# A change to a kernel

A Trainium2 kernel in Tile. Each change is traced through the code before it is run; then its result is given, and at the end why.

## The inputs

From the reference program:

~~~python
kernel_name = 'mk_gnn_ffn_d4_gnn_r32_202eb6'
~~~

The reference program's inputs, by name, type and shape:

~~~text
x: float32 [3125, 256]
src: int32 [50000]
dst: int32 [50000]
L0_gnn_W: float32 [256, 256]
L0_gnn_att_src: float32 [4, 64]
L0_gnn_att_dst: float32 [4, 64]
L0_gnn_bias: float32 [256]
L0_ffn_router_w: float32 [8, 256]
L0_ffn_w1: float32 [8, 256, 256]
L0_ffn_b1: float32 [8, 256]
L0_ffn_w2: float32 [8, 256, 256]
L0_ffn_b2: float32 [8, 256]
L1_gnn_W1: float32 [256, 256]
L1_gnn_a1_src: float32 [4, 64]
L1_gnn_a1_dst: float32 [4, 64]
L1_gnn_W2: float32 [256, 256]
L1_gnn_a2_src: float32 [1, 256]
L1_gnn_a2_dst: float32 [1, 256]
L1_ffn_U_i: float32 [256, 256]
L1_ffn_V_i: float32 [256, 256]
L1_ffn_b_i: float32 [256]
L1_ffn_U_f: float32 [256, 256]
L1_ffn_V_f: float32 [256, 256]
L1_ffn_b_f: float32 [256]
L1_ffn_U_c: float32 [256, 256]
L1_ffn_V_c: float32 [256, 256]
L1_ffn_b_c: float32 [256]
L1_ffn_U_o: float32 [256, 256]
L1_ffn_V_o: float32 [256, 256]
L1_ffn_b_o: float32 [256]
L2_gnn_W1: float32 [256, 256]
L2_gnn_b1: float32 [256]
L2_gnn_W2: float32 [256, 256]
L2_gnn_b2: float32 [256]
L2_gnn_W3: float32 [256, 256]
L2_gnn_b3: float32 [256]
L2_ffn_Wr: float32 [256, 8]
L2_ffn_br: float32 [8]
L2_ffn_ln_g: float32 [8, 256]
L2_ffn_ln_b: float32 [8, 256]
L2_ffn_W1: float32 [8, 256, 1024]
L2_ffn_b1: float32 [8, 1024]
L2_ffn_W2: float32 [8, 1024, 256]
L2_ffn_b2: float32 [8, 256]
L3_gnn_W: float32 [256, 256]
L3_ffn_Wg: float32 [256, 8]
L3_ffn_bg: float32 [8]
L3_ffn_W1: float32 [8, 256, 512]
L3_ffn_b1: float32 [8, 512]
L3_ffn_W2: float32 [8, 512, 256]
L3_ffn_b2: float32 [8, 256]
~~~

## The kernel

This version passes the check below. Parts that the changes do not touch are left out, as marked.

~~~python
from contextlib import ExitStack, nullcontext
import concourse.bass as bass
import concourse.tile as tile
from concourse import mybir
from concourse.ap import dram_disjoint_views
from concourse._compat import with_exitstack
from concourse.masks import make_identity
F32 = mybir.dt.float32
I32 = mybir.dt.int32
BF16 = mybir.dt.bfloat16
FP16 = mybir.dt.float16
AF = mybir.ActivationFunctionType
ALU = mybir.AluOpType
AX = mybir.AxisListType
PSUM = bass.MemoryType.PSUM
DRAM = bass.MemoryType.DRAM
P = 128
N = 3125
NT = 25
NP = NT * P
LAST = N - (NT - 1) * P
D = 256
KD = D // P
NH, HC = 4, 64
E = 8
EP, ET = 125, 400
DUMP = NP * NP
GRP = 5
WIN, HALF = 16, 100
# ... lines 30 to 32 left out
GROUP, MANY = 32, 5
QUAD = P // GROUP
APART = 9
FIRST, SECOND, THIRD = 9, 12, 17
GROUPED = (NT - APART) * QUAD
# ... lines 38 to 40 left out
PAIR = 2
# ... lines 42 to 54 left out
EPS = 1e-5
# ... lines 56 to 59 left out
def even_spans(width, tiles=NT):
    count = -(-tiles // width)
    cuts = [-(-tiles * i // count) for i in range(count + 1)]
    return [(a, b - a) for a, b in zip(cuts, cuts[1:])]
class Net:
    def __init__(self, ctx, tc, w, out):
        self.tc, self.nc, self.w, self.out = tc, tc.nc, w, out
        nc = tc.nc
        const = ctx.enter_context(tc.tile_pool(name="const", bufs=1))
        dram = ctx.enter_context(tc.tile_pool(name="dram", bufs=1, space=DRAM))
# ... lines 70 to 74 left out
        self.expo = const.tile([P, NT], F32, name="expo")
# ... lines 76 to 86 left out
        self.after = const.tile([P, P], F32, name="after")
# ... lines 88 to 108 left out
        self.turned = dram.tile([GROUPED, MANY * P], BF16, name="turned")
# ... lines 110 to 134 left out
        first = counted("first", [P, E], [[EACH, E]], 0, 0)
        counted("place", [P, 1], [[0, 1]], 0, 1)
        rows = counted("rows2", [P, NT, 1], [[2 * P, NT], [0, 1]], 0, 2)
# ... lines 138 to 163 left out
    def pool(self, ctx, name, bufs, **kw):
        if "space" not in kw:
            kw["reuse_waits"] = "tile"
        return ctx.enter_context(self.tc.tile_pool(name=name, bufs=bufs, **kw))
    def load(self, pool, name, shape, rearrange=None, **kw):
        t = pool.tile(shape, F32, name=name)
        src = self.w[name]
        self.nc.sync.dma_start(t, src.rearrange(rearrange, **kw) if rearrange else src)
        return t
# ... lines 173 to 182 left out
        for t0 in range(0, NT - 1, 6):
# ... lines 184 to 196 left out
    def results_by_tile(self, ctx, each=3, ahead=4):
# ... lines 198 to 200 left out
        def load(t0):
            n = min(each, NT - t0)
            got = pool.tile([P, each, 2, D], F32, name="got")
            full = min(n, NT - 1 - t0)
            if full:
                nc.sync.dma_start(
                    got[:, :full],
                    self.results[2 * t0 * P : 2 * (t0 + full) * P, :].rearrange(
                        "(t p r) d -> p t r d", p=P, r=2
                    ),
                )
            if t0 + n == NT:
                nc.sync.dma_start(
                    got[:LAST, n - 1],
                    self.results[2 * (NT - 1) * P : 2 * N, :].rearrange("(p r) d -> p r d", r=2),
                )
            loaded.append(got)
        def add(t):
            while len(loaded) * each < min(t + each * ahead - each + 1, NT):
                load(len(loaded) * each)
# ... lines 221 to 228 left out
        for t0 in range(0, each * ahead, each):
            load(t0)
        return add
    def store_sums(self, t):
        self.nc.scalar.dma_start(self.sums[t * P : (t + 1) * P, :], self.x[:, t, :])
    def load_sums(self):
        for t0, n in spans(3):
            self.nc.sync.dma_start(
                self.x[:, t0 : t0 + n, :],
# ... lines 238 to 273 stand in the diff
            dst, src[:, t, :], mean, rstd, op0=ALU.subtract, op1=ALU.mult
        )
    def normed_by_scalar(self, dst, src, stats, t):
        mean, rstd, less = stats(t)
        self.nc.scalar.activation(dst, src[:, t, :], AF.Identity, scale=rstd, bias=less)
    def inverse_root(self, pool, to, var):
        nc, shape = self.nc, list(to.shape)
        sum_, half, square = [pool.tile(shape, F32, name=f"root{i}") for i in range(3)]
        nc.vector.tensor_scalar(sum_, var, EPS, None, op0=ALU.add)
        nc.vector.tensor_scalar(half, sum_, -0.5, None, op0=ALU.mult)
        nc.vector.tensor_scalar(
            to.bitcast(I32), sum_.bitcast(I32), -0.5, float(0x5F3759DF), op0=ALU.mult, op1=ALU.add
        )
        for i in range(3):
            nc.vector.tensor_mul(square, to, to)
            nc.vector.tensor_mul(square, square, half)
            nc.vector.scalar_tensor_tensor(to, square, 1.5, to, op0=ALU.add, op1=ALU.mult)
    def transposed(self, psum, dst, src):
        nc = self.nc
        pt = psum.tile([P, KD, P], F32, name="tp", padded_shape=[P, 512 // P, P])
        for k in range(KD):
            made = nc.tensor.transpose(pt[:, k, :], src[:, k * P : (k + 1) * P], self.ident)
        nc.scalar.copy(dst, pt)
        return made.ins
    def in_line(self, turn, use, ahead=2):
        for t in range(NT + ahead):
            if t < NT:
                ins = turn(t)
            if t >= ahead:
                with self.tc.issue_after(ins):
                    use(t - ahead)
    def product(self, ps, xt, wt):
        for k in range(KD):
            self.nc.tensor.matmul(ps, xt[:, k, :], wt[:, k, :], start=(k == 0), stop=(k == KD - 1))
    def edges_by_window(self, ctx, c, keep):
        nc = self.nc
        psum = self.pool(ctx, "tabps", 2, space=PSUM)
# ... lines 311 to 320 left out
        def number(name, pattern, rows=P, to=None, channel=0):
# ... lines 322 to 351 left out
        row = c.tile([HALF, 3], I32, name="row")
        first = c.tile([HALF, 3], F32, name="first")
# ... lines 354 to 365 left out
        for m, cut in ((HALF, slice(0, 2)), (GROUPED, slice(2, 3))):
# ... lines 367 to 370 left out
        nc.vector.tensor_scalar(first, first, 0.0, None, op0=ALU.max)
        nc.vector.tensor_copy(row, first)
        nc.vector.tensor_scalar(row, row, RUN.bit_length() - 1, None, op0=ALU.logical_shift_right)
        rows = c.tile([HALF, 3, MANY], I32, name="rows")
# ... lines 375 to 423 left out
        for of, to in ((source, self.from_), (rel, self.within)):
# ... lines 425 to 436 left out
        part = c.tile(sides, I32, name="part")
# ... lines 438 to 464 left out
        turned = []
# ... lines 466 to 537 left out
        for t0, n in spans(4):
# ... lines 539 to 553 left out
        few, two, some = 8, 2, 4
        block, end = 2 * P // WIN, NT * P // WIN
        now = {}
# ... lines 557 to 618 left out
            before = c.tile([P, P], F32, name="before")
# ... lines 620 to 656 left out
                    first = wk.tile([EP, block], F32, name="first")
# ... lines 658 to 672 left out
        psum = self.pool(ctx, "degpsum", 1, space=PSUM)
# ... lines 674 to 689 left out
        for t0 in range(0, ET, eight):
# ... lines 691 to 705 left out
    def table_columns(self, pool, t0, n, width, loops, few=GRP):
# ... lines 707 to 739 left out
    def attention_weights(self, pool, name, att, nh):
# ... lines 741 to 748 left out
        for i, a in enumerate(att):
            row = self.load_row(pool, a, D).rearrange("p (h c) -> p h c", h=nh)
# ... lines 751 to 787 left out
        for t0, n in spans(5):
# ... lines 789 to 807 left out
    def sweep(self, ctx, name, nh, psum, hv, target, begin, step, finish, apart):
# ... lines 809 to 815 left out
        chunks = even_spans(wide, apart.start)
        steps = 0
        q, rest = target_rows(*chunks[0]), apart.rest
        for i, (t0, n) in enumerate(chunks):
# ... lines 820 to 822 left out
            for s in range(NT):
                v = []
                for h in range(nh):
# ... lines 826 to 828 left out
                    nc.vector.scalar_tensor_tensor(
                        to, q[:, h, :w], hv[:, s, h, D // nh + 1 : D // nh + 2], cols[s],
                        op0=ALU.max, op1=ALU.mult,
                    )
                    v.append(to)
                step(acc, s, v)
                steps += n
                apart.upto(apart.share + (1 - apart.share) * steps / (apart.start * NT))
                for _ in range(apart.pace):
                    if rest and s > 0:
                        rest.pop(0)()
                if s == NT - 6 and i + 1 < len(chunks):
# ... lines 841 to 847 stand in the diff
        nc = self.nc
        nh = den.shape[-1]
        low = pool.tile([P, NT, nh], F32, name=name + "low")
        nc.vector.tensor_scalar(low, den, TINY, None, op0=ALU.is_gt)
        nc.vector.tensor_scalar(low, low, -1.0, 1.0, op0=ALU.mult, op1=ALU.add)
        nc.vector.tensor_mul(low, low, need.unsqueeze(2).to_broadcast([P, NT, nh]))
# ... lines 854 to 857 left out
        nc.vector.tensor_copy(self.flags[:, flag : flag + 1], pc[:1, :1])
    def attend4(self, ctx, name, psum, hv, target, loops, need, flag, done, rows, times,
                ready=None, ahead=None):
# ... lines 861 to 864 left out
        small, source = hv[:, :, :, HC], hv[:, :, :, HC + 1]
# ... lines 866 to 873 left out
        def step(acc, s, v):
            first, last, w = s == 0, s == NT - 1, v[0].shape[-1]
            made = None
            for h in (1, 0, 3, 2):
                r = h % 2 * HC
                with self.tc.issue_after(made) if made else nullcontext():
                    made = nc.tensor.matmul(
                        acc[h // 2][r : r + HC, :w], hv[:, s, h, :HC], v[h],
                        start=first, stop=last, tile_position=(0, r),
                    ).ins
# ... lines 884 to 906 left out
        def finish_apart(t, acc):
            inv = two.tile([P, 1, nh], F32, name="inv1")
            inverse(inv, acc[:, :, HC].unsqueeze(1), t, 1)
            pieces = numbers(t, acc[:, :, :HC], inv[:, 0, :])
            first = t - (t - apart.start) % PAIR
            if ready and (t == NT - 1 or t - first == PAIR - 1):
                apart.rest += ready(psum, first, t - first + 1)
            return pieces
        apart = GatheredAttention(self, ctx, name, psum, rows, target, times, finish_apart)
        if ahead:
            ahead(apart)
        accp = self.pool(ctx, name + "acc", 1, space=PSUM)
        def finish(t0, n, acc):
# ... lines 920 to 936 left out
            pieces = [sums]
            for j in range(n):
                more = []
                pieces.append(lambda j=j, more=more: more.extend(rows(j)))
                pieces += [lambda i=i, more=more: more[i]() if i < len(more) else None
                           for i in range(2)] if not loops else []
            for j in range(0, n if ready else 0, PAIR):
                pieces += ready(psum, t0 + j, min(PAIR, n - j))
# ... lines 945 to 951 stand in the diff
        accp = self.pool(ctx, name + "acc", 5, space=PSUM)
        target = self.prepare(one, psum, name, 1, hv, rows)
        dens = one.tile([P, NT, 1], F32, name=name + "dens")
        def begin(n):
            return [accp.tile([P, 512], F32, name="acc") for j in range(n)]
        def step(acc, s, v):
            for j, a in enumerate(acc):
                nc.tensor.matmul(
                    a[:, : D + 1], v[0][:, j * P : (j + 1) * P], hv[:, s, 0, : D + 1],
                    start=(s == 0), stop=(s == NT - 1),
                )
        def end(t, acc):
            den = dens[:, t, :]
            nc.vector.tensor_copy(den, acc[:, D : D + 1])
            inv = two.tile([P, 1], F32, name="inv")
# ... lines 967 to 977 stand in the diff
        self.sweep(ctx, name, 1, psum, hv, target, begin, step, finish, apart)
        self.missed(two, psum, name, dens, need, flag)
    def gnn0(self, experts):
        nc, x = self.nc, self.x
        with ExitStack() as ctx:
            c = self.pool(ctx, "g0const", 1)
            wk = self.pool(ctx, "g0work", 2)
            hv = c.tile([P, NT, NH, HC + 2], F32, name="g0hv")
# ... lines 986 to 988 left out
            with ExitStack() as edges_too, ExitStack() as early:
                with self.tc.using_default_side("right"):
# ... lines 991 to 993 left out
                wt = self.attention_weights(
                    pc, "L0_gnn_W", [f"L0_gnn_att_{side}" for side in ("src", "dst")], NH
# ... lines 996 to 999 left out
                psum = self.pool(early, "g0projps", 4, space=PSUM)
                z = pc.tile([P, ROW], F32, name="z")
                nc.vector.memset(z, 0.0)
                nc.sync.dma_start(self.results[2 * NP : 2 * NP + P, :], z[:, :D])
                nc.sync.dma_start(self.slots[0:P, :], z)
                stats = self.norm_stats(pc, x)
                xts = {}
                def turn(t):
                    xn = pw.tile([P, D], F32, name="xn")
                    self.normed(xn, x, stats, t)
                    xts[t] = pw.tile([P, KD, P], F32, name="xt")
                    xts["normed"] = nc.vector.scalar_tensor_tensor(
                        x[:, t, :], x[:, t, :], -1.0, xn, op0=ALU.add, op1=ALU.add
                    ).ins
                    return self.transposed(psum, xts[t], xn)
                self.in_line(turn, lambda t: self.values(psum, xts[t], wt, hv, t))
                self.edges_by_column(work, keep, xts["normed"], *edges)
                target = self.prepare(prep, psum, "g0a", NH, hv, self.scored[0])
                early.close()
                experts.begin(ctx)
                self.first_attention(experts, wk, hv, target, bias, keep, edges_too, loads)
    def first_attention(self, experts, wk, hv, target, bias, keep, edges, loads):
        nc, x = self.nc, self.x
        def done(t, num, inv):
            rows = wk.tile([P, NH, HC], F32, name="rows")
# ... lines 1025 to 1035 left out
        with ExitStack() as inner:
            psum = self.pool(inner, "g0aps", 3, space=PSUM)
            def ahead(apart):
                with ExitStack() as ctx, self.tc.using_default_side("right"):
                    windows = self.table(ctx, keep, psum)
                    for i, window in enumerate(windows):
                        window()
                        apart.share = 0.55 * (i + 1) / len(windows)
                        apart.upto(apart.share)
                        if apart.rest:
                            apart.rest.pop(0)()
                edges.close()
                for load in loads:
                    load()
            self.attend4(
                inner, "g0a", psum, hv, target, True, self.real, 1, done, self.scored[0],
# ... lines 1052 to 1058 stand in the diff
            need = c.tile([P, NT], F32, name="need")
            nc.vector.tensor_scalar(need, self.deg, 1.0, None, op0=ALU.is_gt)
            hv2 = c.tile([P, NT, 1, D + 2], F32, name="g1bhv")
            wt2 = self.attention_weights(
                c, "L1_gnn_W2", [f"L1_gnn_a2_{side}" for side in ("src", "dst")], 1
            )
            with ExitStack() as first:
# ... lines 1066 to 1068 left out
                with ExitStack() as inner, self.tc.using_default_side("right"):
                    pc = self.pool(inner, "g1proj", 1)
                    pw = self.pool(inner, "g1projwork", 4)
                    psum = self.pool(inner, "g1projps", 6, space=PSUM)
                    results = self.results_by_tile(inner)
                    wt = self.attention_weights(
                        pc, "L1_gnn_W1", [f"L1_gnn_a1_{side}" for side in ("src", "dst")], NH
                    )
                    stats = self.norm_stats(pc, x, ready=results)
                    xts = {}
                    def turn(t):
                        xn = pw.tile([P, D], F32, name="xn")
                        self.normed_by_scalar(xn, x, stats, t)
                        xts[t] = pw.tile([P, KD, P], F32, name="xt")
                        return self.transposed(psum, xts[t], xn)
                    self.in_line(turn, lambda t: self.values(psum, xts[t], wt, hv1, t))
                psum = self.pool(first, "g1aps", 3, space=PSUM)
                def between(t, num, inv):
                    rows = wk.tile([P, NH, HC], F32, name="rows")
# ... lines 1088 to 1091 left out
                    xt = wk.tile([P, KD, P], F32, name="ht")
                    return [
                        lambda: self.transposed(psum, xt, rows.rearrange("p h c -> p (h c)")),
                        lambda: self.values(psum, xt, wt2, hv2, t),
                    ]
                target = self.prepare(c1, psum, "g1a", NH, hv1, self.scored[1])
                self.attend4(
                    first, "g1a", psum, hv1, target, False, need, 2, between, self.scored[1],
                    (SECOND, 25.1, 16.0, 355.0, 1),
                )
            def done(t, num, inv):
                nc.vector.scalar_tensor_tensor(
                    x[:, t, :], num, inv, x[:, t, :], op0=ALU.mult, op1=ALU.add
# ... lines 1105 to 1114 stand in the diff
        self.product(ph[:, :D], xt, wt)
        vals = hv[:, t, :, 0:HC]
        nc.scalar.copy(vals, ph[:, :D].rearrange("p (h c) -> p h c", c=HC))
        a_src, a_src02, a_dst = scores
        for a, to in ((att[0], a_src), (att[1], a_dst)):
# ... lines 1120 to 1126 left out
    def attend(self, ctx, name, nh, loops, hv, scores, done):
# ... lines 1128 to 1134 left out
        accp = self.pool(ctx, name + "acc", 1, space=PSUM)
        psum = self.pool(ctx, name + "ps", 3, space=PSUM)
        for t0, n in spans(wide):
# ... lines 1138 to 1214 left out
                rows = two.tile([P, NH, HC], F32, name="rows")
# ... lines 1216 to 1219 left out
    def layer_tiles(self, pool, name, nh):
        hv = pool.tile([P, NT, NH, HC + 1], F32, name=name + "hv")
# ... lines 1222 to 1224 left out
    def gnn0_general(self):
        nc, x = self.nc, self.x
        with ExitStack() as ctx:
            c = self.pool(ctx, "gen_g0const", 1)
            wk = self.pool(ctx, "gen_g0work", 2)
            hv, scores = self.layer_tiles(c, "gen_g0", NH)
            bias = self.load_row(c, "L0_gnn_bias", D)
            with ExitStack() as inner:
# ... lines 1233 to 1237 left out
                stats = self.norm_stats(pc, x)
                for t in range(NT):
                    xn = pw.tile([P, D], F32, name="xn")
                    self.normed(xn, x, stats, t)
                    xt = pw.tile([P, KD, P], F32, name="xt")
# ... lines 1243 to 1274 left out
                        xn = pw.tile([P, D], F32, name="xn")
                        self.normed(xn, x, stats, t)
                        xt = pw.tile([P, KD, P], F32, name="xt")
# ... lines 1278 to 1294 left out
        for t0, n in even_spans(wide):
# ... lines 1296 to 1307 left out
    def convolve_rows(self, cpool, accp, loops, hs, done, ready, loads):
        nc = self.nc
        wide = 2
        step, waiting = 0, []
        for t0, n in spans(wide):
# ... lines 1313 to 1327 left out
            for s in range(NT):
# ... lines 1329 to 1334 left out
                while waiting and waiting[0][0] <= step:
                    waiting.pop(0)[1]()
            for t in range(n):
                done(t0 + t, [acc[t][:, i * D : (i + 1) * D] for i in range(len(hs.shape) - 2)])
            for lag, piece in ready(t0, n):
                waiting.append((step + lag, piece))
            waiting.sort(key=lambda entry: entry[0])
        return [piece for _, piece in loads + waiting]
    def gcn(self, name, weights, biases, loops, experts, split=True):
        nc, x = self.nc, self.x
        with ExitStack() as ctx:
            held = ctx.enter_context(ExitStack())
# ... lines 1347 to 1361 left out
            bs = [self.load(c, b, [P, KD]) for b in biases[:-1]]
# ... lines 1363 to 1373 left out
            stats = self.norm_stats(c, x)
# ... lines 1375 to 1381 left out
            def turn(t):
                xn = wk.tile([P, D], F32, name="xn")
                self.normed_by_scalar(xn, x, stats, t)
                xts[t] = wk.tile([P, KD, P], F32, name="xt")
                return self.transposed(psum, xts[t], xn)
# ... lines 1387 to 1398 left out
            for i in range(len(weights) - 1):
# ... lines 1400 to 1404 left out
                def done(t0, n, acc, i=i, after=after, next_layer=next_layer):
                    w = n * P
                    agg = aggs.tile([P, KD, 4 * P], F32, name="agg")
                    for f in range(KD):
                        a = agg[:, f, :w]
                        nc.vector.tensor_mul(a, acc[f][:, :w], dis[:, t0 * P : t0 * P + w])
                        nc.scalar.activation(a, a, AF.Relu, bias=bs[i][:, f : f + 1])
# ... lines 1412 to 1420 left out
                self.convolve(cpool, accp, loops, hs, done)
# ... lines 1422 to 1425 left out
            loads = [(10 + i * 360 // len(loads), load) for i, load in enumerate(loads)]
# ... lines 1427 to 1436 left out
            def ready(t0, n):
                pieces = experts.front(psum, t0, n)
                if t0 + n == NT - 1:
                    lags = [1] + [16 + j for j in range(n)] + [20, 23, 25]
                else:
                    lags = [2] + [34 + 4 * j for j in range(n)] + [46, 58, 70]
                lags += lags[-1:] * (len(pieces) - len(lags))
                if t0 + n == CERTAIN:
                    lags[-1] += 32
                return zip(lags, pieces)
# ... lines 1447 to 1453 stand in the diff
        W = NG * J
        G, L = GROUPS, CHUNK
# ... lines 1456 to 1475 stand in the diff
            moved = c.tile([P, 2, G, J], F32, name="moved")
            start_t = c.tile([P, 2, KD, R], F32, name="startt")
            def quarters(pz, stationary, moving, start, stop):
                for q in range(Q):
                    s = stationary[q] if isinstance(stationary, list) else stationary
                    m = moving if len(moving.shape) == 2 else moving[:, q, :]
                    made = nc.tensor.matmul(
                        pz[q * R : (q + 1) * R, :], s, m,
                        start=start, stop=stop, tile_position=(0, q * R),
# ... lines 1485 to 1499 stand in the diff
                        pz = psz.tile([P, W], F32, name="px", padded_shape=[P, 512])
                        for k in range(KD):
                            quarters(pz, steps[:, k, g, s, :], us[:, k], k == 0, k == KD - 1)
                        nc.vector.tensor_add(pre[:, g, s, :], pz, bs)
            with ExitStack() as inner:
# ... lines 1505 to 1511 stand in the diff
                nc.vector.memset(hist[:, :, L - 1], 0.0)
                def before_h(g, s):
                    pz = psum[g].tile([P, W], F32, name="pz", padded_shape=[P, 512])
                    made = nc.tensor.matmul(
                        pz, self.ident, pre[:, g, s, :], start=True, stop=False
                    )
                    return pz, made.ins
                def round_(begin=0):
                    first = wk.tile([P, 2, J], F32, name="first")
                    celt = wk.tile([P, KD, R], F32, name="celt")
                    nc.vector.tensor_copy(start_t[:, 0, :, 1:], hist[:, 1, L - 1, :, 0 : R - 1])
                    nc.vector.transpose(celt.rearrange("p k r -> p (k r)"), ends[:, 1, 1, :])
                    nc.vector.tensor_copy(start_t[:, 1, :, 1:], celt[:, :, 0 : R - 1])
# ... lines 1525 to 1532 left out
                    def carried(g):
                        to = wk.tile([P, J], F32, name=f"hc{g}")
# ... lines 1535 to 1537 left out
                    for g in range(G):
                        tile, last = before_h(g, begin)
                        pz.append(tile)
                    for s in range(begin, L):
                        for g in range(G):
                            with self.tc.issue_after(last):
                                for k in range(KD):
                                    made = quarters(
                                        pz[g], ht[g][:, k, :], vs[:, k], False, k == KD - 1
# ... lines 1547 to 1559 left out
                            now = wk.tile([P, J], F32, name=f"cell{g}")
                            made = nc.vector.scalar_tensor_tensor(
# ... lines 1562 to 1586 left out
                for b in range(0, R, R // 2):
                    cut = slice(b, b + R // 2)
# ... lines 1589 to 1619 left out
class GatheredAttention:
    def __init__(self, net, ctx, name, psum, rows, target, times, done):
        self.net, self.rows, self.done, self.psum = net, rows, done, psum
# ... lines 1623 to 1645 left out
        self.rest, self.share = [], 0
        self.got, self.columns, self.waiting = [], {}, []
        for t in range(self.start, NT):
            now, state = delay + (t - self.start) * each, {}
            for j in range(MANY):
                self.waiting.append(
                    (now + (j + 1) / MANY * each,
                     lambda t=t, j=j, state=state: self.some(t, j, state))
                )
            self.waiting.append((now + each + 6.0, lambda t=t, state=state: self.end(t, state)))
        self.waiting.sort(key=lambda entry: entry[0])
        self.fetch(AHEAD)
    def fetch(self, upto):
        nc, nh = self.net.nc, self.nh
        for n in range(len(self.got), min(upto, (NT - self.start) * MANY)):
            t, j = self.start + n // MANY, n % MANY
            if j == 0:
                to = self.columns[t] = self.work.tile([P, MANY * P], BF16, name="columns")
                w = (t - APART) * QUAD
                nc.sync.dma_start(
                    to,
                    self.net.turned[w : w + QUAD, :].unsqueeze(1).to_broadcast(
# ... lines 1668 to 1671 left out
            for g in range(QUAD):
                index = self.net.from_[:, (t - APART) * QUAD + g, j : j + 1]
                nc.gpsimd.indirect_dma_start(
                    out=tile[:, g, :], out_offset=None, in_=self.rows,
                    in_offset=bass.IndirectOffsetOnAxis(ap=index, axis=0),
                )
            self.got.append(tile)
    def upto(self, share):
# ... lines 1680 to 1685 stand in the diff
        hot = state["hot"] = work.tile(four, F32, name="hot")
        w = (t - APART) * QUAD
        within = net.within[:, w : w + QUAD, :].rearrange("p g j -> p (g j)")
        nc.vector.tensor_tensor(
            hot, within.unsqueeze(2).to_broadcast(four),
            net.places.unsqueeze(1).to_broadcast(four), op=ALU.is_equal,
        )
        columns = self.columns.pop(t)
        nc.vector.tensor_scalar(columns, columns, net.within32, None, op0=ALU.is_equal)
# ... lines 1695 to 1702 left out
        factor = state["factor"] = work.tile([P, MANY, QUAD, nh], F32, name="factor")
        nc.vector.tensor_reduce(
            factor.rearrange("p j g h -> p (j g) h"),
# ... lines 1706 to 1709 left out
    def some(self, t, j, state):
# ... lines 1711 to 1714 left out
        rows = self.got[n].rearrange("p g (h c) -> p g h c", h=nh)
        factor = state["factor"][:, j]
        nc.vector.tensor_max(factor, factor, rows[:, :, :, width + 1])
        if j % 2:
            for g in range(QUAD):
                for h in range(nh):
                    part = rows[:, g, h, : width + 1]
                    nc.scalar.mul(part, part, factor[:, g, h : h + 1])
        else:
            part = rows[:, :, :, : width + 1]
# ... lines 1725 to 1728 left out
        made = None
        for g in reversed(range(QUAD)):
            with self.net.tc.issue_after(made) if made else nullcontext():
                made = nc.tensor.matmul(
# ... lines 1733 to 1738 left out
    def end(self, t, state):
        nh = self.nh
        acc = state["acc"][:, : D + 2 * nh].rearrange("p (h c) -> p h c", h=nh)
        for i, piece in enumerate(self.done(t, acc)):
            self.waiting.append((self.now + 4.0 * (i + 1), piece))
        self.waiting.sort(key=lambda entry: entry[0])
class Experts:
    def __init__(self, net, ctx, name, hid, router, w1, b1, w2, b2, bias=None, gain=None,
                 shift=None, keep_tokens=False, weighted=True, store=False, early=0, ahead=0,
                 more=0):
        self.net, self.nc, self.tc, self.name, self.hid = net, net.nc, net.tc, name, hid
# ... lines 1750 to 1753 left out
        self.ctx = ctx
# ... lines 1755 to 1768 left out
        self.upto = c.tile([P, E], F32, name="upto")
# ... lines 1770 to 1782 left out
        self.wk = self.net.pool(ctx, self.name + "front", 2)
# ... lines 1784 to 1804 left out
    def normalized(self, src, dsts):
        nc, n = self.nc, len(src)
        mv = self.wk.tile([P, PAIR, 2], F32, name="mv")
        for j, x in enumerate(src):
            st = self.wk.tile([P, 6], F32, name="bnst")
            nc.vector.bn_stats(st, x)
            nc.vector.bn_aggr(mv[:, j, :], st)
        rstd = self.wk.tile([P, PAIR], F32, name="rstd")
# ... lines 1813 to 1818 left out
        nc, net, x = self.nc, self.net, self.net.x
        few = PAIR
        ts = slice(t0, t0 + n)
        src = [x[:, t, :] for t in range(t0, t0 + n)]
# ... lines 1823 to 1826 left out
            rows = got["rows"] = self.sends.tile([P, few, ROW], F32, name="rows")
# ... lines 1828 to 1830 left out
                plain = got["plain"] = self.big.tile([P, few, D], F32, name="plain")
# ... lines 1832 to 1838 left out
        def turn(j):
            net.transposed(bank(), got["xnt"][:, j], got["tokens"][j])
            if self.keep:
                nc.vector.tensor_add(src[j], src[j], got["tokens"][j])
# ... lines 1843 to 1887 left out
            nc.vector.tensor_copy(got["rows"][:, :n, D + 1 : D + 2], slots[:, :, 1:])
# ... lines 1889 to 1957 left out
        pieces = [norm] + [lambda j=j: turn(j) for j in range(n)] + [route, place]
# ... lines 1959 to 2090 left out
        nc.vector.tensor_scalar(start, start, float(P), None, op0=ALU.mult)
# ... lines 2092 to 2118 left out
        cuts = []
# ... lines 2120 to 2155 left out
    def load(self, i):
        nc, net, hid = self.nc, self.net, self.hid
        rows = self.slot_rows.tile([P, 2, ROW], F32, name="slots")
        for j in range(self.size(i)):
            at = nc.values_load(
                self.regs[0:1, i, 2 + j : 3 + j], SP_ONLY, min_val=0, max_val=E * EACH - P,
                skip_runtime_bounds_check_because="clamped on the chip",
            )
            nc.sync.dma_start(rows[:, j, :], net.slots[bass.ds(at, P), :])
        e = nc.values_load(
            self.regs[0:1, i, 0:1], SP_ONLY, min_val=0, max_val=E - 1,
            skip_runtime_bounds_check_because="clamped on the chip",
        )
        first = self.firsts.tile([P, self.first_part.shape[-1]], F32, name="first")
        nc.sync.dma_start(
            first, self.first_part[bass.ds(e, 1), :, :].rearrange("e p c -> (e p) c")
        )
        self.state[i] = {
            "rows": rows, "w1": first[:, : 2 * hid], "par": first[:, 2 * hid : -D],
            "shift": first[:, -D:],
        }
    def run(self, planned=False, rest=()):
        nc, net, tc, x = self.nc, self.net, self.tc, self.net.x
        hid = self.hid
        nhc = hid // P
        with ExitStack() as ctx:
# ... lines 2182 to 2202 left out
            def turn(i):
                st, n = state[i], size(i)
                xt = st["xt"] = wk.tile([P, KD, 2, P], F32, name="xt")
                pt = psum.tile([P, KD, 2, P], F32, name="tp")
                for k in range(KD):
                    for j in range(n):
                        nc.tensor.transpose(
                            pt[:, k, j, :], st["rows"][:, j, k * P : (k + 1) * P], net.ident
                        )
                if self.own:
                    for k in range(KD):
                        nc.scalar.activation(
                            xt[:, k, :n, :], pt[:, k, :n, :], AF.Identity,
                            scale=st["par"][:, nhc + k : nhc + k + 1],
                            bias=st["par"][:, nhc + KD + k : nhc + KD + k + 1],
                        )
                else:
                    nc.scalar.copy(xt[:, :, :n, :], pt[:, :, :n, :])
                at = 2 * i if n == 2 else PAIRS + i
                own = st["rows"][:, :n, D]
                if not self.store:
                    own = tos.tile([P, 2], F32, name="own")[:, :n]
                    nc.vector.tensor_tensor(
                        own, st["rows"][:, :n, D + 1], self.numbers[:, at : at + n],
                        op=ALU.is_equal,
                    )
                    nc.vector.tensor_add(own, own, st["rows"][:, :n, D])
                elif self.weighted:
                    second = tos.tile([P, 2], I32, name="second")[:, :n]
                    nc.vector.tensor_tensor(
                        second, st["rows"][:, :n, D + 1], self.numbers[:, at : at + n],
                        op=ALU.is_equal,
                    )
                    part = st["part"] = self.shares[:, at : at + n]
                    nc.vector.tensor_copy(part, st["rows"][:, :n, D + 2])
                    nc.vector.copy_predicated(part, second, st["rows"][:, :n, D + 3])
                mine = st["mine"] = self.result_rows[:, at : at + n]
                nc.vector.copy_predicated(mine, self.valid[:, at : at + n], own)
            def expand(i):
# ... lines 2242 to 2248 left out
                for m0 in range(0, nhc, 2):
                    ph = psh.tile([P, 2, 2, P], F32, name="ph")
                    for m in range(m0, m0 + 2):
                        for k in range(KD):
                            made = nc.tensor.matmul(
# ... lines 2254 to 2264 left out
            def shrink(i):
                st, n = state.pop(i), size(i)
                py = psy.tile([P, 2, D], F32, name="py")
# ... lines 2268 to 2274 left out
                made = nc.vector.tensor_add(
# ... lines 2276 to 2282 left out
                rows = tos.tile([P, 2], I32, name="to")
# ... lines 2284 to 2302 left out
            for i in range(SURE + 2):
# ... lines 2304 to 2308 left out
                rest = rest[some:]
# ... lines 2310 to 2324 left out
def last_blocks(net, name):
# ... lines 2326 to 2335 left out
    with ExitStack() as part:
        f3 = Experts(
            net, part, "f3" + name, 512, "L3_ffn_Wg", "L3_ffn_W1", "L3_ffn_b1", "L3_ffn_W2",
# ... lines 2339 to 2341 left out
def general(net):
# ... lines 2343 to 2346 left out
    with ExitStack() as part:
        f0 = first_experts(net, part, "f0general")
        net.gnn0_general()
        with ExitStack() as ctx:
            psum = net.pool(ctx, "gen_f0ps", 2, space=PSUM)
            f0.begin(ctx)
            for t0, n in spans(PAIR):
                for piece in f0.front(psum, t0, n):
                    piece()
        for load in f0.open_weights():
            load()
        f0.run()
    with ExitStack() as part:
        add = net.results_by_tile(part)
# ... lines 2361 to 2363 left out
    net.recurrence("gen_l", general=True)
    last_blocks(net, "general")
@with_exitstack
def gnn_ffn_kernel(ctx: ExitStack, tc: tile.TileContext, w, out: bass.AP):
    net = Net(ctx, tc, w, out)
    nc = tc.nc
    with ExitStack() as part:
# ... lines 2371 to 2378 stand in the diff
        total = c.tile([1, 1], F32, name="total")
        nc.vector.tensor_reduce(total, net.flags, AX.X, ALU.add)
        bad = c.tile([1, 1], I32, name="bad")
        nc.vector.tensor_copy(bad, total)
        again = nc.values_load(bad[0:1, 0:1], min_val=0, max_val=2**20)
    with tc.If(again > 0):
        general(net)
def laid_out(inputs):
# ... lines 2387 to 2407 left out
    ):
        first = a.pop(w1)
        first = first.reshape(E, KD, P, -1).transpose(0, 2, 1, 3).reshape(E, P, -1)
        params = [a.pop(k).transpose(1, 0, 2) for k in parts]
        second = np.broadcast_to(a.pop(b2)[:, None, :], (E, P, D))
# ... lines 2413 to 2415 left out
    for part, to in (("U", "lstm_u"), ("V", "lstm_v"), ("b", "lstm_b")):
# ... lines 2417 to 2440 left out
~~~

## The check

Each version is built for the chip and then run in the instruction-level simulator with its race detector on. The run must end, and the outputs must be finite and agree with the reference within bounds. A version can fail by a data race, a semaphore race, a deadlock, NaN or inf, wrong values, a read of memory that it has not written, or a refusal by the build. The simulator fills memory that was never written with NaN and refuses most reads of bytes that still belong to an earlier tile. Tile gives a tile its slot at its first write; tiles of one tag take their slots in the order in which the code first writes them, while other ready work may be reordered; a deadlock over slots is found when the kernel is built.

## Change 1, to the kernel above

~~~diff
--- before.py
+++ after.py
@@ -238,36 +238,40 @@
                 self.sums[t0 * P : (t0 + n) * P, :].rearrange("(t p) d -> p t d", p=P),
             )
     def norm_stats(self, pool, src, plain=False, ready=None):
-        nc, few = self.nc, 5
-        made = []
-        def make(t0):
-            mv = pool.tile([P, few, 2], F32, name=f"mv{t0}")
-            rstd = pool.tile([P, few], F32, name=f"rstd{t0}")
-            for j in range(few):
-                if ready is not None:
-                    ready(t0 + j)
-                st = pool.tile([P, 6], F32, name="bnst")
-                nc.vector.bn_stats(st, src[:, t0 + j, :])
-                nc.vector.bn_aggr(mv[:, j, :], st)
-            if plain:
-                self.inverse_root(pool, rstd, mv[:, :, 1])
-            else:
-                nc.vector.tensor_scalar(rstd, mv[:, :, 1], EPS, None, op0=ALU.add)
-                self.last_pow = nc.gpsimd.tensor_tensor(
-                    rstd, rstd, self.expo[:, :few], op=ALU.pow
-                ).ins
-            less = pool.tile([P, few], F32, name=f"less{t0}")
-            nc.vector.scalar_tensor_tensor(
-                less, mv[:, :, 0], -1.0, rstd, op0=ALU.mult, op1=ALU.mult
-            )
-            made.append((mv, rstd, less))
+        made = {}
+        cuts = [0, 2, *range(5, NT + 1, 5)]
         def of(t):
-            while len(made) * few < min(t + 3, NT):
-                make(len(made) * few)
-            mv, rstd, less = made[t // few]
-            j = t % few
-            return mv[:, j, 0:1], rstd[:, j : j + 1], less[:, j : j + 1]
+            while len(made) < min(t + 3, NT):
+                t0 = len(made)
+                few = cuts[cuts.index(t0) + 1] - t0
+                made.update(self.stats_of(pool, src, range(t0, t0 + few), plain, ready))
+            return made[t]
         return of
+    def stats_of(self, pool, src, tiles, plain=False, ready=None):
+        nc, few, t0 = self.nc, len(tiles), tiles[0]
+        mv = pool.tile([P, few, 2], F32, name=f"mv{t0}")
+        rstd = pool.tile([P, few], F32, name=f"rstd{t0}")
+        for j, t in enumerate(tiles):
+            if ready is not None:
+                ready(t)
+            st = pool.tile([P, 6], F32, name="bnst")
+            nc.vector.bn_stats(st, src[:, t, :])
+            nc.vector.bn_aggr(mv[:, j, :], st)
+        if plain:
+            self.inverse_root(pool, rstd, mv[:, :, 1])
+        else:
+            nc.vector.tensor_scalar(rstd, mv[:, :, 1], EPS, None, op0=ALU.add)
+            self.last_pow = nc.gpsimd.tensor_tensor(
+                rstd, rstd, self.expo[:, :few], op=ALU.pow
+            ).ins
+        less = pool.tile([P, few], F32, name=f"less{t0}")
+        nc.vector.scalar_tensor_tensor(
+            less, mv[:, :, 0], -1.0, rstd, op0=ALU.mult, op1=ALU.mult
+        )
+        return {
+            t: (mv[:, j, 0:1], rstd[:, j : j + 1], less[:, j : j + 1])
+            for j, t in enumerate(tiles)
+        }
     def normed(self, dst, src, stats, t):
         mean, rstd, less = stats(t)
         self.nc.vector.tensor_scalar(
@@ -841,7 +845,8 @@
                     following = target_rows(*chunks[i + 1])
             rest += finish(t0, n, acc)
             q = following
-        apart.upto(2)
+        while apart.waiting:
+            apart.next()
         while rest:
             rest.pop(0)()
     def missed(self, pool, psum, name, den, need, flag):
@@ -945,7 +950,7 @@
             return pieces
         self.sweep(ctx, name, nh, psum, hv, target, begin, step, finish, apart)
         self.missed(two, psum, name, dens, need, flag)
-    def attend1(self, ctx, name, psum, hv, need, flag, done, rows, times):
+    def attend1(self, ctx, name, psum, hv, need, flag, done, rows, times, ready):
         nc = self.nc
         one = self.pool(ctx, name + "one", 1)
         two = self.pool(ctx, name + "two", 2)
@@ -967,11 +972,11 @@
             nc.vector.tensor_scalar(inv, den, 1e-37, None, op0=ALU.max)
             nc.vector.reciprocal(inv, inv)
             done(t, acc[:, :D], inv)
-            return []
+            return ready([t])
         def finish(t0, n, acc):
             for j in range(n):
                 end(t0 + j, acc[j])
-            return []
+            return ready(range(t0, t0 + n))
         apart = GatheredAttention(
             self, ctx, name, psum, rows, target, times, lambda t, acc: end(t, acc[:, 0, :])
         )
@@ -1052,7 +1057,7 @@
                 (FIRST, 30.0, 6.0, 450.0, 2), experts.front, ahead,
             )
             experts.schedule(self.pool(inner, "g0plan", 1))
-    def gnn1(self):
+    def gnn1(self, held):
         nc, x = self.nc, self.x
         with ExitStack() as ctx:
             c = self.pool(ctx, "g1const", 1)
@@ -1105,10 +1110,12 @@
                 )
             with ExitStack() as inner:
                 psum = self.pool(inner, "g1bps", 2, space=PSUM)
+                made, turned = self.open_recurrence(held, psum)
                 self.attend1(
                     inner, "g1b", psum, hv2, need, 3, done, self.scored[2],
-                    (THIRD, 25.1, 16.0, 219.0, 1),
-                )
+                    (THIRD, 25.1, 16.0, 219.0, 1), turned,
+                )
+            return made
     def project(self, pool, psum, xt, t, wt, att, nh, hv, scores):
         nc = self.nc
         ph = psum.tile([P, 512], F32, name="tp")
@@ -1447,7 +1454,52 @@
             rest = self.convolve_rows(cpool, accp, loops, hs, add, ready, loads)
             held.close()
             experts.run(rest=rest)
-    def recurrence(self, name, general=False):
+    def recurrence_weights(self, c):
+        nc = self.nc
+        Q, R, NG = 4, 32, 3
+        J = D // Q
+        W = NG * J
+        us = self.load(c, "lstm_u", [P, KD, Q, W], "(k p) q g j -> p k q (g j)", p=P)
+        vs = self.load(c, "lstm_v", [P, KD, Q, W], "p k q g j -> p k q (g j)")
+        bs = c.tile([P, W], F32, name="bs")
+        for q in range(Q):
+            row = self.w["lstm_b"][:, q].rearrange("o g j -> o (g j)")
+            nc.sync.dma_start(bs[q * R : (q + 1) * R, :], row.to_broadcast([R, W]))
+        nc.vector.tensor_scalar(bs[:, : 2 * J], bs[:, : 2 * J], 0.5, None, op0=ALU.mult)
+        for t, first, rest in ((us, 0.5, 1.0), (vs, 0.25, 0.5)):
+            for cut, factor in ((slice(0, 2 * J), first), (slice(2 * J, W), rest)):
+                if factor != 1.0:
+                    for k in range(KD):
+                        nc.vector.tensor_scalar(
+                            t[:, k, :, cut], t[:, k, :, cut], factor, None, op0=ALU.mult
+                        )
+        return us, vs, bs, None
+    def open_recurrence(self, ctx, psum):
+        with self.tc.using_default_side("right"):
+            c = self.pool(ctx, "lfirst", 1)
+            wk = self.pool(ctx, "lfirstwork", 3)
+        us, vs, bs, _ = self.recurrence_weights(c)
+        xt = c.tile([P, KD, NP], F32, name="xt")
+        def turned(tiles):
+            stats = {}
+            def turn(t):
+                xn = wk.tile([P, D], F32, name="xn")
+                self.normed_by_scalar(xn, self.x, stats.get, t)
+                return xn
+            def first():
+                stats.update(self.stats_of(wk, self.x, tiles, True))
+            pieces = [first, lambda: None]
+            for t in tiles:
+                xn = []
+                pieces.append(lambda t=t, xn=xn: xn.append(turn(t)))
+                pieces.append(
+                    lambda t=t, xn=xn: self.transposed(
+                        psum, xt[:, :, t * P : (t + 1) * P], xn[0]
+                    )
+                )
+            return pieces
+        return (us, vs, bs, xt), turned
+    def recurrence(self, name, general=False, turned=None):
         nc, x = self.nc, self.x
         Q, R, NG = 4, 32, 3
         J = D // Q
@@ -1456,20 +1508,7 @@
         T = G * R * L
         with ExitStack() as ctx:
             c = self.pool(ctx, name + "const", 1)
-            us = self.load(c, "lstm_u", [P, KD, Q, W], "(k p) q g j -> p k q (g j)", p=P)
-            vs = self.load(c, "lstm_v", [P, KD, Q, W], "p k q g j -> p k q (g j)")
-            bs = c.tile([P, W], F32, name="bs")
-            for q in range(Q):
-                row = self.w["lstm_b"][:, q].rearrange("o g j -> o (g j)")
-                nc.sync.dma_start(bs[q * R : (q + 1) * R, :], row.to_broadcast([R, W]))
-            nc.vector.tensor_scalar(bs[:, : 2 * J], bs[:, : 2 * J], 0.5, None, op0=ALU.mult)
-            for t, first, rest in ((us, 0.5, 1.0), (vs, 0.25, 0.5)):
-                for cut, factor in ((slice(0, 2 * J), first), (slice(2 * J, W), rest)):
-                    if factor != 1.0:
-                        for k in range(KD):
-                            nc.vector.tensor_scalar(
-                                t[:, k, :, cut], t[:, k, :, cut], factor, None, op0=ALU.mult
-                            )
+            us, vs, bs, xt = turned or self.recurrence_weights(c)
             pre = c.tile([P, G, L, W], F32, name="pre")
             hist = c.tile([P, G, L, KD, R], F32, name="hist")
             ends = c.tile([P, 2, G, J], F32, name="ends")
@@ -1485,15 +1524,16 @@
                     )
                 return made.ins
             with ExitStack() as inner:
-                wk = self.pool(inner, name + "projwork", 3)
-                xt = self.pool(inner, name + "projx", 1).tile([P, KD, NP], F32, name="xt")
-                psum = self.pool(inner, name + "projps", 4, space=PSUM)
                 psz = self.pool(inner, name + "projpz", 4, space=PSUM)
-                stats = self.norm_stats(wk, x, plain=True)
-                for t in range(NT):
-                    xn = wk.tile([P, D], F32, name="xn")
-                    self.normed(xn, x, stats, t)
-                    self.transposed(psum, xt[:, :, t * P : (t + 1) * P], xn)
+                if xt is None:
+                    wk = self.pool(inner, name + "projwork", 3)
+                    xt = self.pool(inner, name + "projx", 1).tile([P, KD, NP], F32, name="xt")
+                    psum = self.pool(inner, name + "projps", 4, space=PSUM)
+                    stats = self.norm_stats(wk, x, plain=True)
+                    for t in range(NT):
+                        xn = wk.tile([P, D], F32, name="xn")
+                        self.normed(xn, x, stats, t)
+                        self.transposed(psum, xt[:, :, t * P : (t + 1) * P], xn)
                 steps = xt[:, :, :T].rearrange("p k (b g s) -> p k g s b", g=G, s=L)
                 for g in range(G):
                     for s in range(L):
@@ -1505,7 +1545,7 @@
                 wk = self.pool(inner, name + "work", 3)
                 psum = [self.pool(inner, f"{name}ps{g}", 2, space=PSUM) for g in range(G)]
                 pst = self.pool(inner, name + "pst", 1, space=PSUM)
-                hall = c.tile([P, KD, NP], F32, name="hall")
+                hall = xt if turned else c.tile([P, KD, NP], F32, name="hall")
                 nc.gpsimd.memset(hall[:, :, T:], 0.0)
                 nc.vector.memset(ends, 0.0)
                 nc.vector.memset(start_t, 0.0)
@@ -1680,6 +1720,10 @@
         self.now = share * self.whole
         while self.waiting and self.waiting[0][0] <= self.now:
             self.waiting.pop(0)[1]()
+    def next(self):
+        due, piece = self.waiting.pop(0)
+        self.now = max(self.now, due)
+        piece()
     def begin(self, t, state):
         net, nc, nh, work = self.net, self.net.nc, self.nh, self.work
         four = [P, QUAD * MANY, GROUP]
@@ -2371,8 +2415,8 @@
         f0 = first_experts(net, part, "f0")
         net.gnn0(f0)
         f0.run(planned=True)
-    net.gnn1()
-    net.recurrence("l")
+    with ExitStack() as part:
+        net.recurrence("l", turned=net.gnn1(part))
     last_blocks(net, "")
     with ExitStack() as part:
         c = net.pool(part, "last", 1)
~~~

### Trace

1. The diff in order.
- `norm_stats`: list `made` becomes a dict, cuts at 0, 2, 5, 10 and so on; tags `mv{t0}`, `rstd{t0}`, `less{t0}`, `bnst`.
- `stats_of`: the old `make` body over any run of tiles.
- `sweep`: `apart.upto(2)` becomes a loop over `apart.next()`.
- `attend1`: takes `ready`; `end` and `finish` return pieces.
- `gnn1(held)`: calls `open_recurrence(held, psum)`, returns `made`.
- `recurrence_weights`: moved loads of `us`, `vs`, `bs`.
- `open_recurrence`: pools `lfirst`, `lfirstwork` on the right; `xt`; PSUM tag `tp` in `g1bps`.
- `recurrence`: takes `turned`, skips its own norm and transposes, and uses `hall = xt`.
- `GatheredAttention.next`, and the call site under `part`.

2. `cuts = [0, 2, *range(5, NT + 1, 5)]` is 0, 2, 5, 10, 15, 20, 25. At t=0 the loop needs `len(made) >= 3`: it makes 0..1, length 2, then 2..4, length 5. At t=3 it needs 6: `t0` = 5, `few` = 5. At t=22 it needs 25: `t0` = 20 gives 25, and the loop ends. `cuts.index(t0)` always finds its value, since length moves from cut to cut. `ready(t)` is still called with 0, 1, 2... in order. In `gnn0`, `turn(t)` rewrites `x[:, t, :]` only after `of(t)` made that tile's statistics.

3. Operands of `stats_of`. `self.expo[:, :few]` is at most 5 of 25 columns. With `plain`, `inverse_root` takes `rstd` [P, few] and `mv[:, :, 1]` [P, few]; its `root{i}` tiles take that shape. The returned `mv[:, j, 0:1]` and the rest are [P, 1]. `normed_by_scalar(xn, self.x, stats.get, t)` unpacks three values and passes `rstd` and `less` as scale and bias of an SBUF activation, which the Trainium skill gives as `func(scale * in + bias)` with per-partition operands. `less` is written in `stats_of`, so nothing is unwritten.

4. Do closures bind wrongly? Each `turned(tiles)` call has its own `stats`, `turn`, `first` and `pieces`. The loop lambdas bind `t=t, xn=xn`. `tiles` is a list or a range, both with `len` and index 0. Order in one call: first, an empty piece, then turn and transpose per tile. With n=4 that is ten pieces. `rest` is `apart.rest`, popped from the front, so statistics precede their readers. Gathered pieces go in at `now + 4`, +8, +12, +16 for one tile and stay sorted. A chunk's pieces and a gathered tile's may interleave, but share no dict.

5. Do pieces run before `x` is final? `end` calls `done(t, acc[:, :D], inv)`, which writes `x[:, t, :]`, before `return ready([t])`; `finish` calls every `end` first. The VectorE write and the later reads by `bn_stats` and ScalarE are accesses to one tile, so Tile gives the waits. Nothing printed in `gnn1` after `done` writes `x`.

6. Could pieces be lost at the end of the sweep? The third attention has `times` (17, 25.1, 16.0, 219.0, 1). Gathered tiles are 17..24. The last `end` is due at 25.1 + 7*16 + 22 = 159.1, its last piece about 175, below 219 if the fields are delay, each and whole as the constructor's `delay` and `each` suggest. Whatever the schedule, `while apart.waiting: apart.next()` also consumes pieces that `end` appends, and it stops since transposes append nothing. The loop over `rest` then drains the chunk pieces. So all 25 tiles of `xt` are written before `gnn1` returns. The old `upto(2)` would have left appended pieces behind; the new loop does not.

7. PSUM slots, the likeliest trouble. `g1bps` has 2 slots, and `accp` takes 5 banks, so at most 3 banks are left. A single two-slot tag fits there, two would need 4. `transposed` and `project` name their tiles `tp`; the lines that name the gathered accumulator and `prepare`'s tiles are left out. If they also use `tp`, no bank is added: 2 + 5 = 7. A printed clue is `project`'s `ph`, also named `tp`, and `g1aps` carries transposes under one pool as well. The printed lines do not show a second tag here.

8. Can two live accumulators with a transpose close a cycle? If the accumulator's first write comes with the first `some`, tile t's successor starts at now + 16 + 3.2 = 19.2 and t's `end` is due at 22. So for 2.8 units both slots may be held. A transpose in that window asks for a third slot. It needs the accumulator of t freed, hence the reads in `end`; those need only t's five `some` matmuls, all traced by now + 16, before the transpose. `end` needs no result of the blocked transpose: its `inv`, `dens` and `x` writes are independent. Tile lets other ready work pass, so `end` is scheduled and the slot returns. A transpose outside the window takes the free slot and gives it up at `nc.scalar.copy`. No cycle appears. The transposes also write whole separate banks from those of open accumulation groups, so the zero-region clearing that the Trainium skill gives for `first_mm` does not reach a partial sum.

9. SBUF slots of `lfirstwork`, 3 each. `xn` is written in one piece and read in the next of its own stream; with two streams at most two are outstanding. Tags `mv{t0}` are distinct: chunks start below 17, singles are 17..24, each first written once. `bnst` and `root{i}` rotate within VectorE work that does not wait on later pieces.

10. Pool lifetime. `lfirst` and `lfirstwork` lie on the right under `held`, which is `part`. The earlier right-side pools of `gnn1` close with its `inner`. `gnn1`'s left pools close first, and `part` outlives `recurrence`, so `us`, `vs`, `bs`, `xt` are live through it. Space: `us` and `vs` 6144 each, `bs` 768, `xt` 25600: 38656 bytes, plus about 7 KiB of work. In `recurrence` the weights and `hall` were already counted, so the growth there is at most the work pool. In `attend1`, `hv1` (26400 bytes) and the four-head tiles of `first` are gone. The full total cannot be formed.

11. `hall = xt if turned`. Shape [P, KD, NP] F32 matches. `steps` reads `xt[:, :, :T]` for `pre` in the first `inner`; later writes to those columns get write-after-read waits, and `memset(hall[:, :, T:])` touches only columns that `steps` does not read. After that `pre`, not `xt`, is the printed operand. Hall's writers are left out, but reuse cannot leave unwritten bytes. GpSimd touches only SBUF here.

12. The fallback. `recurrence("gen_l", general=True)` has `turned` None, so weights come from `recurrence_weights(c)` with `xt` None; the old block runs, 4 + 4 PSUM banks, and `hall` is a fresh tile. `G`, `L` and `T` are still defined.

13. Weighing: the riskiest new access is the transpose's `tp` slot beside the gathered accumulators, closed by `end` not depending on it, with tag names the remaining doubt. Next is SBUF room in `attend1`. No printed line leads to a fault, so the forecast is that the version passes.

Verdict before the run: it passes the check (chance of passing: 81 in 100).

### Result

The version passed the check. It also gave the right result on a Trainium2 chip.

## Why change 1 passed

A near version read memory that it had not written, or went out of bounds:

~~~text
RuntimeError: Attempt to read data for sbuf tensor xt_13825 (id: 1699) accessed memory that's potentially conflicting with
  - xn_10202 (line 1084, id: 1336)
~~~

From that version to this one:

~~~diff
--- before.py
+++ after.py
@@ -846,5 +846,6 @@
             rest += finish(t0, n, acc)
             q = following
-        apart.upto(2)
+        while apart.waiting:
+            apart.next()
         while rest:
             rest.pop(0)()
@@ -1720,4 +1721,8 @@
         while self.waiting and self.waiting[0][0] <= self.now:
             self.waiting.pop(0)[1]()
+    def next(self):
+        due, piece = self.waiting.pop(0)
+        self.now = max(self.now, due)
+        piece()
     def begin(self, t, state):
         net, nc, nh, work = self.net, self.net.nc, self.nh, self.work
~~~

The place most easily broken is the tail of the gathered tiles. Each `end` appends its pieces at `self.now + 4.0 * (i + 1)`, and `upto` sets `self.now` to its target before it runs anything. An `end` first reached inside `apart.upto(2)` therefore dates its pieces past the target, and the loop test leaves them in `waiting`. With `return ready([t])` those pieces are the statistics, normalisation and transpose that write one tile of `xt`.

`while apart.waiting: apart.next()` tests only for emptiness, so appended pieces also run before `recurrence` reads `xt`. This rule comes from the code.

The near version differs only there. Its message has a read of `xt_13825` meeting bytes of `xn_10202`. The line number given fits `xn` of `gnn1`'s first projection, a right-side pool closed before `lfirst` opens on that side; the read thus met columns of `xt` never written over that old tile.

The lines that unpack `times` are left out. If 25.1 is the spacing and 16.0 the delay, the last `end` falls at 16 + 8 × 25.1 + 6 = 222.8, past 219. Its four pieces would be due at 442 to 454, beyond 438, so tile 24 is likely the one lost.

The trace in hindsight. The forecast was right. Step 6 decided it: the new loop drains appended pieces "Whatever the schedule".

Step 6 is likely false in "The last `end` is due at 25.1 + 7*16 + 22 = 159.1": that guesses at left-out unpacking. With those dates `upto(2)` would lose nothing, against the near run; the other field order gives 222.8.

Step 8's 19.2 and 22 rest on the same guess; with spacing 25.1 they are 30.12 and 31.1.

Step 2 is false in "At t=22 it needs 25: `t0` = 20 gives 25": tiles 20 to 24 are made at t=18, which needs 21.

Steps 7 and 10 rested on left-out tag names and an unformed total; the pass shows only that the pools fit.

To carry over. When a scheduler's queued pieces start to append further pieces that write needed data, check that the final drain runs until the queue is empty, and whether its clock is advanced before the pieces date their successors.
